# A change to a kernel

A Trainium2 kernel in raw Bass. Each change is traced through the code before it is run; then its result is given, and at the end why.

## The inputs

From the reference program:

~~~python
kernel_name = 'mk_gnn_ffn_d4_gnn_r16_c83fb4'
~~~

The reference program's inputs, by name, type and shape:

~~~text
x: float32 [3125, 256]
src: int32 [50000]
dst: int32 [50000]
edge_attr_256: float32 [50000, 256]
L0_gnn_W: float32 [256, 256]
L0_gnn_b: float32 [256]
L0_ffn_Wr: float32 [256, 8]
L0_ffn_W1s: float32 [256, 1024]
L0_ffn_b1s: float32 [1024]
L0_ffn_W2s: float32 [1024, 256]
L0_ffn_b2s: float32 [256]
L0_ffn_W1p: float32 [8, 256, 1024]
L0_ffn_b1p: float32 [8, 1024]
L0_ffn_W2p: float32 [8, 1024, 256]
L0_ffn_b2p: float32 [8, 256]
L1_gnn_W1: float32 [256, 512]
L1_gnn_b1: float32 [512]
L1_gnn_bn_gamma: float32 [512]
L1_gnn_bn_beta: float32 [512]
L1_gnn_W2: float32 [512, 256]
L1_gnn_b2: float32 [256]
L1_gnn_ln_w: float32 [256]
L1_gnn_ln_b: float32 [256]
L1_gnn_gn_w: float32 [256]
L1_gnn_gn_b: float32 [256]
L1_gnn_gn_ms: float32 [256]
L1_ffn_router_w: float32 [32, 256]
L1_ffn_router_b: float32 [32]
L1_ffn_W1: float32 [32, 256, 64]
L1_ffn_b1: float32 [32, 64]
L1_ffn_W2: float32 [32, 64, 256]
L1_ffn_b2: float32 [32, 256]
L2_gnn_W_s: float32 [256, 256]
L2_gnn_W_t: float32 [256, 256]
L2_gnn_W_attn: float32 [1, 256]
L2_gnn_W_fc: float32 [256, 256]
L2_gnn_b_fc: float32 [256]
L2_ffn_gate_w: float32 [256, 16]
L2_ffn_gate_b: float32 [16]
L2_ffn_w1: float32 [16, 256, 512]
L2_ffn_b1: float32 [16, 512]
L2_ffn_w2: float32 [16, 512, 256]
L2_ffn_b2: float32 [16, 256]
L2_ffn_gamma: float32 [256]
L2_ffn_beta: float32 [256]
L3_gnn_W: float32 [256, 256]
L3_gnn_attn_l: float32 [4, 64]
L3_gnn_attn_r: float32 [4, 64]
L3_ffn_W_fx: float32 [256, 512]
L3_ffn_b_fx: float32 [512]
L3_ffn_W_x: float32 [256, 512]
L3_ffn_b_x: float32 [512]
L3_ffn_W_slice: float32 [64, 64]
L3_ffn_b_slice: float32 [64]
L3_ffn_W_q: float32 [64, 64]
L3_ffn_W_k: float32 [64, 64]
L3_ffn_W_v: float32 [64, 64]
L3_ffn_W_out: float32 [512, 256]
L3_ffn_b_out: float32 [256]
L3_ffn_temperature: float32 [1, 8, 1, 1]
~~~

## The kernel

This version passes the check below. Parts that the changes do not touch are left out, as marked.

~~~python
from contextlib import ExitStack
import numpy as np
import concourse.bass as bass
import concourse.mybir as mybir
F32 = mybir.dt.float32
I32 = mybir.dt.int32
U32 = mybir.dt.uint32
BF16 = mybir.dt.bfloat16
F16 = mybir.dt.float16
ALU = mybir.AluOpType
ACT = mybir.ActivationFunctionType
AXX = mybir.AxisListType.X
ENG = mybir.EngineType
N = 3125
D = 256
T = 25
PT = 125
NE = 50000
EC = 391
NTE = 415
EP = 416
BIG = 1.0e30
EPS = 1e-5
class Mark:
    def __init__(self, sem, base, total, step):
        self.sem, self.base, self.total, self.step = sem, base, total, step
        self.raised = 0
    def n(self, count):
        assert 0 < count <= self.total, (count, self.total)
        return self.sem, self.base + count * self.step
# ... lines 31 to 34 left out
    def up(self):
        self.raised += 1
        assert self.raised <= self.total, self.total
        return self.sem, self.step
class Ring:
    def __init__(self, marks):
        self.marks = marks
    def up(self, k):
        return self.marks[k % len(self.marks)].up
    def n(self, k):
        return self.marks[k % len(self.marks)].n(k // len(self.marks) + 1)
class Own:
    def __init__(self, sem):
        self.sem, self.count = sem, 0
    @property
    def up(self):
        self.count += 1
        return self.sem, 1
# ... lines 53 to 55 left out
class Kit:
    def __init__(self, nc, ctx, a, out):
        self.nc, self.ctx, self.a, self.out = nc, ctx, a, out
        self.n_sems = 0
        self.spare = {"sig": [], "dma": [], "gather": []}
        self.open = []
        self.every = []
        self.bank = [ctx.enter_context(nc.psum_tensor(f"bank{i}", [128, 512], F32)) for i in range(8)]
        self.met = self.semaphore("met")
        self.own_v = Own(self.semaphore("own_v"))
        self.own_a = Own(self.semaphore("own_a"))
# ... lines 67 to 71 left out
        self.ident = self.cst[:, 0:128]
        self.tri = self.cst[:, 128:256]
        self.ones = self.cst[:, 256:384]
        self.iota = self.cst[:, 384:512]
# ... lines 76 to 79 left out
        self.idxD = sb("idxD", [128, EP], I32)
        self.eidD = sb("eidD", [128, EP], I32)
        self.locD = sb("locD", [128, EP])
# ... lines 83 to 90 left out
        self.wiD = sb("wiD", [128, EP], I32)
        self.wiS = sb("wiS", [128, EP], I32)
        self.eaB = sb("eaB", [128, D])
        self.dis = sb("dis", [128, T])
# ... lines 95 to 97 left out
        self.rs = sb("rs", [128, T])
        self.wb = sb("wb", [128, D])
        self.w_size, self.g_size = 32768, 6144
        self.big = sb("big", [128, self.w_size])
        self.small = sb("small", [128, self.g_size])
        self.w_at = self.g_at = 0
# ... lines 104 to 109 stand in the diff
        self.eaS = self.dram("eaS", [128 * (EP + T) + EC, D])
        self.ytabs = [self.dram(f"ytab{i}", [n * 128, D]) for i, n in enumerate((56, 56, 64))]
    def sb(self, name, shape, dt=F32):
        return self.ctx.enter_context(self.nc.sbuf_tensor(name, shape, dt))
    def dram(self, name, shape, dt=F32):
        return self.nc.dram_tensor(name, shape, dt, kind="Internal").ap()
    def semaphore(self, name):
        self.n_sems += 1
        return self.ctx.enter_context(self.nc.semaphore(f"{name}_{self.n_sems}"))
# ... lines 119 to 124 left out
    def g(self, cols, dt=F32):
        o = self.g_at
        self.g_at += cols
        assert self.g_at <= self.g_size, self.g_at
        x = self.small[:, o:o + cols]
        return x if dt is F32 else x.bitcast(dt)
    def mark(self, total, step=1, keep=False, kind="sig"):
        spare = self.spare[kind]
        phys = spare.pop(0) if spare and not keep else [self.semaphore(kind), 0]
        m = Mark(phys[0], phys[1], total, step)
        phys[1] += total * step
        if not keep:
            self.open.append((kind, phys))
        self.every.append(m)
        return m
    def dma(self, total=1, keep=False, kind="dma"):
        return self.mark(total, 16, keep, kind)
    def ring(self, slots, total, kind="dma", keep=False):
        return Ring([self.dma((total - r + slots - 1) // slots, keep, kind) for r in range(min(slots, total))])
# ... lines 144 to 148 left out
        at = self.loads[self.n_loads % len(self.loads)]
# ... lines 150 to 162 left out
        _, vals = self.nc.values_load_multi_w_load_instructions(
            ap, engines=(etype,), min_val=0, max_val=hi,
            skip_runtime_bounds_check_because="tile numbers are sums of comparisons, bounded by the shapes")
# ... lines 166 to 171 left out
def row_index(ix, k):
    return bass.IndirectOffsetOnAxis(ap=ix[:, k:k + 1], axis=0)
class Offsets:
    def __init__(self, K, etype, table, hi, length=EP):
        self.K, self.etype, self.table, self.hi, self.length = K, etype, table, hi, length
    def at(self, k):
        if k % 16 == 0:
            self.vals = self.K.values(self.etype, self.table[0:1, k:min(k + 16, self.length)], self.hi)
        return self.vals[k % 16]
def ln_tile(K, v, t, src, last=None):
# ... lines 182 to 184 left out
class LnStats:
    def __init__(self, K, fresh=False):
        self.K = K
        self.var, self.root = (K.mark(1) if fresh else None), K.mark(1)
    def scalar(self, a):
        K = self.K
# ... lines 191 to 194 left out
    def vector(self, v):
        K = self.K
        v.wait_ge(*self.root.n(1))
        v.reciprocal(K.rs[0:PT, :], K.sd[0:PT, :]).then_inc(*K.own_v.up)
        v.wait_ge(*K.own_v.all)
def ln_apply(K, v, t, o, src=None):
    return v.tensor_scalar(o, K.xt(t) if src is None else src, K.mv[0:PT, 2 * t:2 * t + 1], K.rs[0:PT, t:t + 1],
                           ALU.subtract, ALU.mult)
class Group:
    def __init__(self, K, n, C, TP, wt, al, slot, row):
        self.K, self.n, self.C, self.TP, self.wt, self.slot, self.row = K, n, C, TP, wt, slot, row
        self.oh = al((n * C + 1) // 2, BF16)
        self.sc = al(n * C)
        self.tot, self.pre, self.nt, self.tbe, self.off, self.cnt = (al(32) for _ in range(6))
        self.ci = al(32, I32)
        self.acc, self.tmp, self.pf, self.kf = (al(C) for _ in range(4))
        self.ki, self.pi = al(C, I32), al(C, I32)
        self.totals, self.sums, self.rows = K.mark(1), K.mark(1), K.mark(1)
    def vector(self, v, val):
        K, n, C, TP, own = self.K, self.n, self.C, self.TP, self.K.own_v
        oh, sc, tot, pre, nt, tbe, off, cnt, ci = self.oh, self.sc, self.tot, self.pre, self.nt, self.tbe, self.off, self.cnt, self.ci
        acc, tmp, pf, kf, ki, pi, wt = self.acc, self.tmp, self.pf, self.kf, self.ki, self.pi, self.wt
# ... lines 217 to 220 left out
        v.tensor_tensor(ohv, val.unsqueeze(1).broadcast_to([PT, n, C]), K.iota[0:PT, 0:n].unsqueeze(2).broadcast_to([PT, n, C]),
                        ALU.is_equal).then_inc(*own.up)
# ... lines 223 to 256 left out
        v.tensor_reduce(acc[0:PT, :], sc[0:PT, 0:n * C].rearrange("p (i c) -> p c i", c=C), AXX, ALU.add).then_inc(*own.up)
        v.wait_ge(*own.all)
        v.tensor_scalar(acc[0:PT, :], acc[0:PT, :], -1.0, None, ALU.add).then_inc(*own.up)
        v.wait_ge(*own.all)
        v.tensor_copy(self.slot, acc[0:PT, :]).then_inc(*own.up)
# ... lines 262 to 271 left out
        v.tensor_copy(self.row, tmp[0:PT, :]).then_inc(*self.rows.up)
# ... lines 273 to 288 left out
    def tensor(self, p):
        K, n, b = self.K, self.n, self.K.bank[7]
        p.wait_ge(*self.totals.n(1))
        p.matmul(b[:, 0:n], K.tri[0:PT, :], self.tot[0:PT, 0:n], start=True, stop=True)
        p.matmul(b[:, 64:64 + n], K.ones[0:PT, :], self.tot[0:PT, 0:n], start=True, stop=True).then_inc(*self.sums.up)
class Rank:
    def __init__(self, K, oh, sc, x, al):
        self.K, self.oh, self.sc, self.x = K, oh, sc, x
        self.kf, self.wf, self.lf, self.t1, self.acc = (al(EC) for _ in range(5))
        self.w16 = al((EC + 1) // 2, F16)[:, 0:EC]
        self.i1, self.slot, self.ki, self.pi = (al(EC, I32) for _ in range(4))
        self.kk, self.pf = al(EC), al(EC)
        self.tot, self.pre, self.cnt, self.nt, self.tbe, self.off, self.ends = (al(32) for _ in range(7))
        self.ci = al(32, I32)
        self.totals, self.sums = K.mark(1, keep=True), K.mark(1, keep=True)
# ... lines 304 to 306 left out
        own = self.K.own_v
# ... lines 308 to 328 left out
    def total(self, v):
        ends = self.sc[:, 0:T * EC].rearrange("p (i c) -> p i c", c=EC)[:, :, EC - 1]
        return v.tensor_copy(self.tot[:, 0:T], ends)
    def tensor(self, p):
        b = self.K.bank[7]
        p.wait_ge(*self.totals.n(1))
        p.matmul(b[:, 0:T], self.K.tri, self.tot[:, 0:T], start=True, stop=True)
        p.matmul(b[:, 64:64 + T], self.K.ones, self.tot[:, 0:T], start=True, stop=True).then_inc(*self.sums.up)
    def starts(self, v):
        own, b = self.K.own_v, self.K.bank[7]
# ... lines 339 to 357 left out
    def place(self, v, i, at):
        return v.scalar_tensor_tensor(out=self.x[:, at * EC:(at + 1) * EC], in0=self.sc[:, i * EC:(i + 1) * EC], scalar=self.off[:, i:i + 1],
                                      in1=self.ohw(i), op0=ALU.add, op1=ALU.mult)
    def slots(self, v):
        own = self.K.own_v
        v.wait_ge(*own.all)
        v.tensor_scalar(self.acc, self.acc, -1.0, None, ALU.add).then_inc(*own.up)
        v.wait_ge(*own.all)
        v.tensor_copy(self.slot, self.acc).then_inc(*own.up)
# ... lines 367 to 376 left out
        K = self.K
# ... lines 378 to 380 left out
class Sort:
    NP = 255
    NS = EC - NP
    def __init__(self, K):
        self.K = K
# ... lines 386 to 389 left out
        self.oh, self.sc = W((T * EC + 1) // 2, F16), W((T * EC + 1) // 2, F16)
        self.x = W(T * EC)
        self.at = K.w_at
        self.rank = Rank(K, self.oh, self.sc, self.x, W)
# ... lines 394 to 397 left out
        self.acc = self.x[:, 0:T * D]
# ... lines 399 to 404 left out
        self.xn, self.xT = [g(D) for _ in range(2)], [g(256) for _ in range(2)]
        self.raw, self.rawf, self.sum, self.sumI, self.locI = g(EP, I32), g(EP), W(EP), W(EP, I32), W(EP, I32)
        self.stats = LnStats(K, fresh=True)
        self.ini_d, self.preset = K.dma(), K.mark(1)
        self.keyed, self.oneh, self.deg = K.mark(1), K.mark(EC), K.mark(EC)
        self.place, self.placed = K.mark(self.NP), K.mark(self.NP)
# ... lines 411 to 416 stand in the diff
        K, a = self.K, self.K.a
        load(s, self.t_dst, self.dI, a["dst"])
        load(s, self.t_src, self.sI, a["src"])
        load(s, self.t_cst, K.cst[:, :], a["cst"])
        load(s, self.t_eps, K.epsT[:, :], a["eps"])
        load(s, self.t_lane, K.lane[:, :], a["lane"])
        load(s, self.t_tokf, K.tokf[:, :], a["tokf"])
        s.wait_ge(*self.preset.n(1))
        s.dma_start(K.recd.rearrange("(p k) f -> p (k f)", p=128), self.zero).then_inc(*self.ini_d.up)
        load(s, self.t_x, K.X[:, :].rearrange("p (t d) -> p t d", d=D), tiles(a["x"]))
        load(s, self.t_w, self.wmat, a["L0_W"])
        load(s, self.t_b, K.wb[:, :], a["L0_b"])
    def sync_tables(self, s, edges):
# ... lines 430 to 436 stand in the diff
            s.wait_ge(*self.sent.n(c))
        s.dma_start(self.raw, K.recd.rearrange("(p k) f -> p (k f)", p=128)).then_inc(*self.got.up)
        for t in range(T - 4, T):
            s.wait_ge(*self.tab.n(t))
    def vector(self, v, edges):
        K, own, r = self.K, self.K.own_v, self.rank
# ... lines 443 to 467 left out
        v.tensor_reduce(r.acc, self.x[:, 0:T * EC].rearrange("p (i c) -> p c i", c=EC), AXX, ALU.add).then_inc(*own.up)
        r.slots(v)
        v.tensor_copy(self.rowD, r.t1).then_inc(*self.rows.up)
# ... lines 471 to 473 left out
        for c in range(EC):
            if c >= 6:
                v.wait_ge(*self.deg.n(c - 5))
            v.tensor_scalar(self.ohl[c % 6][:, 0:PT], self.iota16[:, 0:PT], r.lf[:, c:c + 1], None, ALU.is_equal).then_inc(*self.oneh.up)
# ... lines 478 to 487 left out
                v.wait_ge(*self.t_lane)
            if c >= 20 and c % 14 == 6 and (c - 20) // 14 < T:
                t = (c - 20) // 14
                ln_tile(K, v, t, K.xt(t), self.stats.var if t == T - 1 else None)
        self.stats.vector(v)
# ... lines 493 to 498 stand in the diff
            if e >= 4:
                v.wait_ge(*self.placed.n(e - 3))
            v.tensor_scalar(self.ptile[e % 4], self.iota16, r.kk[:, c:c + 1], None, ALU.is_equal)
            v.tensor_scalar(self.pl[e % 4][0], self.iota16[:, 0:128], r.pf[:, c:c + 1], self.lo[:, c:c + 1], ALU.is_equal, ALU.mult)
            v.tensor_scalar(self.pl[e % 4][1], self.iota16[:, 0:128], r.pf[:, c:c + 1], self.hi[:, c:c + 1],
                            ALU.is_equal, ALU.mult).then_inc(*self.place.up)
# ... lines 505 to 515 left out
        v.tensor_scalar(K.wiD[:, :], K.wtD[:, :], 256.0, None, ALU.mult)
# ... lines 517 to 520 left out
        v.wait_ge(*self.got.n(1))
# ... lines 522 to 525 left out
        v.tensor_scalar(K.idxD[:, :], self.sumI, 7, None, ALU.logical_shift_right)
        v.tensor_scalar(self.locI, self.sumI, 127, None, ALU.bitwise_and).then_inc(*own.up)
        v.wait_ge(*own.all)
        v.tensor_scalar(K.locD[:, :], self.locI, -1.0, None, ALU.add)
    def tensor(self, p):
        K = self.K
        p.wait_ge(*self.t_cst)
        self.rank.tensor(p)
        windows = self.oh[:, 0:T * EC].rearrange("p (i c) -> p i c", c=EC)
        for c in range(EC):
            p.wait_ge(*self.oneh.n(c + 1))
            p.matmul(K.bank[6][0:PT, 0:T], self.ohl[c % 6][:, 0:PT], windows[:, :, c], start=(c == 0), stop=(c == EC - 1)).then_inc(*self.deg.up)
        p.wait_ge(*self.t_w)
        for e in range(self.NP):
# ... lines 540 to 543 left out
            if e % 10 == 7 and e // 10 < T:
# ... lines 545 to 548 left out
                p.transpose(K.bank[2 + t % 2][:, 0:PT], self.xn[t % 2][0:PT, 0:128], K.ident[0:PT, 0:PT])
                p.transpose(K.bank[2 + t % 2][:, 128:128 + PT], self.xn[t % 2][0:PT, 128:256], K.ident[0:PT, 0:PT]).then_inc(*self.flipped.up)
            if e % 10 == 2 and 1 <= e // 10 <= T:
                t = e // 10 - 1
                p.wait_ge(*self.turned.n(t + 1))
                if t >= 2:
                    p.wait_ge(*self.stored.n(t - 1))
# ... lines 556 to 579 stand in the diff
        g.wait_ge(*self.ini_d.n(1))
        for c in range(self.NS):
            if c >= 4:
                g.wait_ge(*self.sent.n(c - 4))
            if 3 <= c < 64:
                g.wait_ge(*self.deg.n(6 * (c - 2)))
            elif c >= 64:
                g.wait_ge(*self.placed.n((3 * (c - 62)) // 2))
            g.indirect_dma_start(out=K.recd, out_offset=bass.IndirectOffsetOnAxis(ap=self.rowD[:, c:c + 1], axis=0),
                                 in_=self.codeI[:, c:c + 1], in_offset=None).then_inc(*self.sent.up(c))
class SourceSort:
    def __init__(self, K, sort):
        self.K, self.sort = K, sort
        self.rank = Rank(K, sort.oh, sort.sc, sort.x[:, T * D:T * D + 2 * EC], K.W)
        self.ini = K.W(EP, I32)
        self.ini_s, self.preset, self.rows = K.dma(keep=True), K.mark(1, keep=True), K.mark(1, keep=True)
        self.of = K.W(EC)
    def sync(self, s):
        K = self.K
        s.wait_ge(*self.preset.n(1))
        s.dma_start(K.recs[0:128 * EP, :].rearrange("(p k) f -> p (k f)", p=128), self.ini).then_inc(*self.ini_s.up)
        s.wait_ge(*self.ini_s.n(1))
    def vector(self, v, step):
        K, own, r = self.K, self.K.own_v, self.rank
        if step == 8:
            v.memset(self.ini, 0).then_inc(*self.preset.up)
        if step == 12:
            r.windows(v, self.sort.sI)
        if step == 20:
            v.tensor_copy(self.of, self.sort.dI).then_inc(*own.up)
# ... lines 610 to 625 left out
        if 120 <= step < 120 + 2 * T:
# ... lines 627 to 630 left out
            elif i == 0:
                v.tensor_copy(r.acc, x).then_inc(*own.up)
            else:
                v.tensor_tensor(r.acc, r.acc, x, ALU.add).then_inc(*own.up)
        if step == 180:
# ... lines 636 to 639 left out
            v.scalar_tensor_tensor(out=K.rowS[:, :], in0=r.wf, scalar=r.kf[:, 0:1], in1=r.t1, op0=ALU.mult, op1=ALU.add).then_inc(*self.rows.up)
# ... lines 641 to 645 left out
    def tensor(self, p, step):
        if step == 92:
            self.rank.tensor(p)
class SourceScatter:
    def __init__(self, K, sort):
        self.K, self.sort = K, sort
        self.sent = K.ring(4, EC, "gather", keep=True)
        self.done = 0
    def gpsimd(self, g, count):
        K = self.K
        if self.done == 0 and count:
            g.wait_ge(*self.sort.rows.n(1))
            g.wait_ge(*self.sort.ini_s.n(1))
        for c in range(self.done, min(self.done + count, EC)):
            if c >= 4:
                g.wait_ge(*self.sent.n(c - 4))
            g.indirect_dma_start(out=K.recs, out_offset=bass.IndirectOffsetOnAxis(ap=K.rowS[:, c:c + 1], axis=0),
                                 in_=K.pkS[:, c:c + 1], in_offset=None).then_inc(*self.sent.up(c))
# ... lines 664 to 667 left out
class EdgeRows:
    NB = 5
    REST = 128 * EP
    def __init__(self, K, sort):
        self.K, self.sort = K, sort
# ... lines 673 to 679 left out
        self.got = K.ring(self.NB, EC, keep=True)
        self.put = K.ring(self.NB, EC, "gather", keep=True)
        self.g_done = self.s_done = 0
    def vector(self, v):
        K, own, r = self.K, self.K.own_v, self.sort.rank
# ... lines 685 to 702 left out
        v.scalar_tensor_tensor(out=self.rowE[:, :], in0=self.padf, scalar=self.fill, in1=r.acc, op0=ALU.mult, op1=ALU.add).then_inc(*self.indexed.up)
# ... lines 704 to 709 left out
    def blanks(self, g):
        K = self.K
        g.wait_ge(*self.indexed.n(1))
        g.wait_ge(*self.last.n(1))
        for i in range(T):
            if i >= 4:
                g.wait_ge(*self.blank.n(i - 4))
            g.indirect_dma_start(out=K.eaS, out_offset=bass.IndirectOffsetOnAxis(ap=self.gapI[:, i:i + 1], axis=0),
                                 in_=self.zero, in_offset=None).then_inc(*self.blank.up(i))
    def gpsimd(self, g, count):
        K = self.K
        for c in range(self.g_done, min(self.g_done + count, EC)):
            g.wait_ge(*self.got.n(c))
            g.indirect_dma_start(out=K.eaS, out_offset=bass.IndirectOffsetOnAxis(ap=self.rowE[:, c:c + 1], axis=0),
                                 in_=self.buf[c % self.NB], in_offset=None).then_inc(*self.put.up(c))
            self.g_done = c + 1
    def sync(self, s, count):
        K = self.K
        for c in range(self.s_done, min(self.s_done + count, EC)):
            n = min(128, NE - 128 * c)
            if c == 0:
                s.wait_ge(*self.indexed.n(1))
            if c >= self.NB:
                s.wait_ge(*self.put.n(c - self.NB))
            s.dma_start(self.buf[c % self.NB][0:n, :], K.a["ea"][128 * c:128 * c + n, :]).then_inc(*self.got.up(c))
            self.s_done = c + 1
# ... lines 736 to 740 left out
class Project:
    def __init__(self, K, n_stores, fresh=False):
        self.K = K
        self.stats = LnStats(K, fresh)
        self.xn = [K.g(D) for _ in range(2)]
        self.xT = [K.g(2 * 128) for _ in range(2)]
        self.normed, self.flipped, self.turned = K.mark(T), K.mark(T), K.mark(T)
        self.product, self.stored = K.mark(T), K.mark(n_stores)
# ... lines 749 to 752 left out
    def transpose(self, p, t):
        K = self.K
# ... lines 755 to 758 left out
        p.transpose(K.bank[t % 2][:, 128:128 + PT], self.xn[t % 2][0:PT, 128:256], K.ident[0:PT, 0:PT]).then_inc(*self.flipped.up)
    def turn(self, a, t):
        a.wait_ge(*self.flipped.n(t + 1))
        if t >= 2:
            a.wait_ge(*self.product.n(t - 1))
        a.activation(pair(self.xT[t % 2], PT), pair(self.K.bank[t % 2], PT), ACT.Copy).then_inc(*self.turned.up)
    def multiply(self, p, t, mats, width):
# ... lines 766 to 769 left out
        m.then_inc(*self.product.up)
def pair(ap, rows):
    return ap[:, 0:256].rearrange("p (c n) -> p c n", c=2)[:, :, 0:rows]
def tiles(ap):
    return ap.rearrange("(t p) d -> p t d", p=PT)
class EdgeSum:
    RG, RO, LAG = 8, 4, 3
    def __init__(self, K, acc, edge_rows=None, beside=None):
        self.K, self.acc, self.edge_rows, self.beside = K, acc, edge_rows, beside
        self.gb = [K.g(D) for _ in range(self.RG)]
        self.oh = [K.g(128) for _ in range(self.RO)]
        self.got = K.ring(self.RG, NTE, "gather")
        self.oneh, self.summed, self.added = K.mark(NTE), K.mark(NTE), K.mark(NTE)
        if edge_rows:
            self.ea = [K.g(D) for _ in range(6)]
            self.ea_in = K.ring(6, NTE)
            self.mixed, self.message = K.mark(NTE), K.mark(NTE)
    def gpsimd(self, g):
        K = self.K
        for k in range(NTE):
            if k >= self.RG:
                g.wait_ge(*self.summed.n(k - self.RG + 1))
            g.indirect_dma_start(out=self.gb[k % self.RG], out_offset=None, in_=K.tabA, in_offset=row_index(K.idxD, k)).then_inc(*self.got.up(k))
    def sync(self, s):
        if self.beside:
            self.beside.sync(s)
        if self.edge_rows:
            for k in range(NTE):
                if k >= 6:
                    s.wait_ge(*self.mixed.n(k - 5))
                s.dma_start(self.ea[k % 6], self.K.eaS[k * 128:(k + 1) * 128, :]).then_inc(*self.ea_in.up(k))
    def vector(self, v):
        K, acc = self.K, self.acc
        at = Offsets(K, ENG.DVE, K.wiD, 24 * 256)
        for i in range(1, NTE + self.LAG):
            if i <= NTE:
                k = i - 1
                if k >= self.RO:
                    v.wait_ge(*self.summed.n(k - self.RO + 1))
                v.tensor_scalar(self.oh[k % self.RO][:, 0:PT], K.iota[:, 0:PT], K.locD[:, k:k + 1], None, ALU.is_equal).then_inc(*self.oneh.up)
                if self.edge_rows:
                    gb = self.gb[k % self.RG]
                    v.wait_ge(*self.got.n(k))
                    v.wait_ge(*self.ea_in.n(k))
                    v.tensor_tensor(gb, gb, self.ea[k % 6], ALU.add).then_inc(*self.mixed.up)
            if i >= self.LAG:
                k = i - self.LAG
                rows = acc[0:PT, bass.ds(at.at(k), D)]
                v.wait_ge(*self.summed.n(k + 1))
                if k:
                    v.wait_ge(*self.added.n(k))
                v.tensor_tensor(rows, rows, K.bank[k % 4][0:PT, 0:D], ALU.add).then_inc(*self.added.up)
            if self.beside:
                self.beside.vector(v, i)
        v.wait_ge(*self.added.all)
    def scalar(self, a):
        if self.edge_rows:
            for k in range(NTE):
                gb = self.gb[k % self.RG]
                a.wait_ge(*self.mixed.n(k + 1))
                a.activation(gb, gb, ACT.Relu).then_inc(*self.message.up)
    def tensor(self, p):
        for k in range(NTE):
            p.wait_ge(*self.oneh.n(k + 1))
            if self.edge_rows:
                p.wait_ge(*self.message.n(k + 1))
            else:
                p.wait_ge(*self.got.n(k))
            if k >= 4:
                p.wait_ge(*self.added.n(k - 3))
# ... lines 840 to 845 stand in the diff
    def vector(self, v):
        K, own = self.K, self.K.own_v
        v.wait_ge(*self.t_b)
        for t in range(T):
            at = self.acc[0:PT, t * D:(t + 1) * D]
            v.scalar_tensor_tensor(out=at, in0=at, scalar=K.dis[0:PT, t:t + 1], in1=K.wb[0:PT, :], op0=ALU.mult, op1=ALU.add).then_inc(*own.up)
# ... lines 852 to 855 left out
class Moe:
    def __init__(self, K, layer, E, top, F, NT, key, router, rbias, ecols, shared=False, post=None, side=None):
        self.K, self.layer, self.E, self.top, self.F, self.NT, self.ecols, self.shared = K, layer, E, top, F, NT, ecols, shared
# ... lines 859 to 861 left out
        C = self.C
        K.w_at, K.g_at = 0, 0
# ... lines 864 to 889 left out
        if shared:
# ... lines 891 to 893 left out
            self.out2, self.added = K.mark(T), K.mark(T)
        self.normed, self.flipped, self.turned = K.mark(T), K.mark(T), K.mark(T)
        self.logits = K.mark(T)
        self.x_out = K.ring(4, T)
        K.close()
        K.g_at = kept[1]
# ... lines 900 to 907 left out
        K.g_at = kept[1]
# ... lines 909 to 916 left out
        self.rows_in = K.ring(self.RX, NT, "gather")
        self.w_in = K.ring(self.RW, NT)
# ... lines 919 to 921 left out
        self.y_out = K.ring(self.RY2, NT)
        K.close()
        K.w_at, K.g_at = (0 if top == 2 else kept[0]), kept[1]
# ... lines 925 to 942 left out
        K, a, E = self.K, self.K.a, self.E
# ... lines 944 to 964 left out
    def scores_vector(self, v):
        K, E = self.K, self.E
# ... lines 967 to 969 left out
        for i in range(T + 3):
# ... lines 971 to 975 left out
            if i >= 3 and self.shared:
# ... lines 977 to 979 left out
                v.tensor_tensor(self.ysh[0:PT, :], K.bank[5][0:PT, 0:D], K.wb[0:PT, :], ALU.add).then_inc(*self.added.up)
                v.wait_ge(*self.added.n(t + 1))
# ... lines 982 to 986 left out
        K, E, own = self.K, self.E, self.K.own_v
# ... lines 988 to 1002 left out
    def scores_flip(self, p, t):
        K = self.K
# ... lines 1005 to 1008 left out
        p.transpose(K.bank[t % 2][:, 128:128 + PT], self.xn[t % 4][0:PT, 128:256], K.ident[0:PT, 0:PT]).then_inc(*self.flipped.up)
    def scores_tensor(self, p):
        K, E, F = self.K, self.E, self.F
# ... lines 1012 to 1015 left out
        for t in range(T + 1):
# ... lines 1017 to 1035 left out
            if t >= 1 and self.shared:
# ... lines 1037 to 1039 left out
                if u:
                    p.wait_ge(*self.added.n(u))
# ... lines 1042 to 1045 left out
    def scores_scalar(self, a):
        K = self.K
# ... lines 1048 to 1050 left out
        for i in range(T + 1):
            if i >= 1 and self.shared:
                self.scores_gelu(a, i - 1, 0)
            if i < T:
# ... lines 1055 to 1057 left out
                a.activation(pair(self.xT[i % 2], PT), pair(K.bank[i % 2], PT), ACT.Copy).then_inc(*self.turned.up)
                a.wait_ge(*self.normed.n(i + 1))
                a.dma_start(K.tabA[i * PT:(i + 1) * PT, :], self.xn[i % 4][0:PT, :]).then_inc(*self.x_out.up(i))
# ... lines 1061 to 1072 left out
    def group_vector(self, v):
        K, own, top, E = self.K, self.K.own_v, self.top, self.E
# ... lines 1075 to 1080 left out
        v.tensor_copy(self.iota16, K.iota).then_inc(*own.up)
# ... lines 1082 to 1091 left out
        for c in range(self.C):
# ... lines 1093 to 1097 left out
            v.tensor_scalar(ohk[0:PT, 64:128], self.iota16[0:PT, 0:64], kf[0:PT, c:c + 1], K.tokf[:, 0:1],
                            ALU.is_equal, ALU.mult).then_inc(*self.placed.up)
# ... lines 1100 to 1124 left out
    def expert_gpsimd(self, g):
        K = self.K
        for k in range(self.NT):
            if k >= self.RX:
                g.wait_ge(*self.e_flip.n(k - self.RX + 1))
            g.indirect_dma_start(out=self.xg[k % self.RX], out_offset=None, in_=K.tabA, in_offset=row_index(self.tix, k)).then_inc(*self.rows_in.up(k))
# ... lines 1131 to 1136 left out
    def expert_vector(self, v):
        K, NT, nh, hc, nch = self.K, self.NT, self.nh, self.hc, self.nch
        at = Offsets(K, ENG.DVE, self.wi2, (self.E - 1) * nch, 64)
        v.wait_ge(*self.t_b1)
        for i in range(NT + self.LS):
            if i < NT:
# ... lines 1143 to 1145 left out
                v.tensor_copy(self.bsel[i % self.RB][0:hc, 0:nch], self.b1[0:hc, bass.ds(off, nch)]).then_inc(*self.e_bias.up)
# ... lines 1147 to 1155 left out
        K, NT, nh, nch, hc, F = self.K, self.NT, self.nh, self.nch, self.hc, self.F
        at = Offsets(K, ENG.PE, self.wiB, (self.E - 1) * self.w2, 64)
# ... lines 1158 to 1195 left out
        K, NT, nh, hc = self.K, self.NT, self.nh, self.hc
        at = Offsets(K, ENG.Activation, self.wi1, (self.E - 1) * self.ecols, 64)
# ... lines 1198 to 1225 left out
    def combine_gpsimd(self, g):
        K = self.K
        for c in range(self.C):
            if c >= self.RY:
                g.wait_ge(*self.c_row.n(c - self.RY + 1))
            g.indirect_dma_start(out=self.yr[c % self.RY], out_offset=None, in_=K.ytabs[self.layer],
                                 in_offset=row_index(self.si, c)).then_inc(*self.y_in.up(c))
    def combine_vector(self, v):
        K, own, E, top = self.K, self.K.own_v, self.E, self.top
# ... lines 1235 to 1270 left out
        K, own = self.K, self.K.own_v
# ... lines 1272 to 1280 left out
        K, own = self.K, self.K.own_v
# ... lines 1282 to 1303 left out
        K = self.K
# ... lines 1305 to 1310 left out
    def combine_tensor(self, p):
        K, E = self.K, self.E
# ... lines 1313 to 1325 left out
    def combine_scalar(self, a):
        K, E = self.K, self.E
# ... lines 1328 to 1337 left out
        K = self.K
# ... lines 1339 to 1367 left out
    def vector(self, v):
        self.scores_vector(v)
        self.K.meet(v, "v")
        self.group_vector(v)
        self.K.meet(v, "v")
        self.expert_vector(v)
        self.K.meet(v, "v")
        self.combine_vector(v)
        self.K.meet(v, "v")
# ... lines 1377 to 1385 left out
    def tensor(self, p):
        self.scores_tensor(p)
        self.K.meet(p, "p")
        self.group_tensor(p)
        self.K.meet(p, "p")
        self.expert_tensor(p)
        self.K.meet(p, "p")
        self.combine_tensor(p)
        self.K.meet(p, "p")
# ... lines 1395 to 1409 left out
class SideWork:
    def __init__(self, edges, edge_count, source, source_count):
        self.edges, self.edge_count, self.source, self.source_count = edges, edge_count, source, source_count
    def gpsimd(self, g, i):
        if self.edges:
            self.edges.gpsimd(g, self.edge_count[i])
        self.source.gpsimd(g, self.source_count[i])
    def sync(self, s, i):
        if self.edges:
            self.edges.sync(s, self.edge_count[i])
class L1Table:
    def __init__(self, K):
        K.w_at = K.g_at = 0
        self.acc, self.h1, self.h2 = K.W(T * D), K.W(4 * N), K.W(2 * N)
class L1Mlp:
    CHUNKS = [(i * 500, min(500, N - i * 500)) for i in range(7)]
    def __init__(self, K, tab, source):
        self.K, self.tab, self.source = K, tab, source
        g = K.g
        K.g_at = 0
# ... lines 1430 to 1442 left out
        self.part, self.total = K.mark(2), K.mark(2)
        self.var2, self.root2, self.scale2, self.final = K.mark(2), K.mark(2), K.mark(1), K.mark(1)
        self.back, self.out = K.mark(T), K.mark(T)
    def sync(self, s):
        a = self.K.a
        load(s, self.t_w1, self.w1, a["L1_w1"])
        load(s, self.t_w2, self.w2, a["L1_w2"])
        load(s, self.t_vec, self.vec, a["L1_vec"])
# ... lines 1451 to 1461 left out
    def tensor(self, p):
        K, acc = self.K, self.tab.acc
# ... lines 1464 to 1499 left out
        K = self.K
# ... lines 1501 to 1526 left out
        K, own = self.K, self.K.own_v
# ... lines 1528 to 1612 left out
class L2Project(Project):
    def __init__(self, K, source):
        self.source = source
        W, g = K.W, K.g
        K.w_at = K.g_at = 0
        self.ps, self.pt, self.acc = W(T * DP, BF16), W(T * DP, BF16), W(T * D)
# ... lines 1619 to 1631 left out
        self.part = [K.mark(2 * T) for _ in range(3)]
        self.got, self.tab = K.dma(), K.ring(4, T)
    def parts(self, t, i):
        return self.prj[2 * (t % 5) + i][0:PT, :], (self.ps, self.pt)[i][0:PT, t * 2 * DP:t * 2 * DP + 3 * DL]
    def gpsimd(self, g):
        for t in range(T):
            if t:
                g.wait_ge(*self.product.n(t))
            self.source.gpsimd(g, 3)
        self.source.gpsimd(g, EC)
    def sync(self, s):
        K, a = self.K, self.K.a
# ... lines 1644 to 1655 left out
        K, own = self.K, self.K.own_v
# ... lines 1657 to 1724 left out
def split_sum(K, p, z, ohT, tab, at, row, identB):
    rows = row.bitcast(BF16)
# ... lines 1727 to 1731 left out
class L2Max:
    def __init__(self, K, proj):
        self.K, self.pr = K, proj
        g = K.g
        K.w_at, K.g_at = proj.w_end, 0
        self.gb = [g(DP) for _ in range(8)]
        self.oh = [g(128) for _ in range(8)]
# ... lines 1739 to 1743 left out
        self.got = K.ring(8, NTE, "gather")
# ... lines 1745 to 1747 left out
    def sync(self, s):
        K, ps = self.K, self.pr.ps
        for t in range(T):
            if t >= 4:
                s.wait_ge(*self.sources.n(t - 4))
            s.dma_start(K.tabB[t * PT:(t + 1) * PT, 0:DP], ps[0:PT, t * 2 * DP:(t + 1) * 2 * DP].bitcast(F32)).then_inc(*self.sources.up(t))
        for t in range(T - 4, T):
            s.wait_ge(*self.sources.n(t))
    def gpsimd(self, g):
        K = self.K
        for k in range(NTE):
            if k >= 8:
                g.wait_ge(*self.z.n(k - 7))
            g.indirect_dma_start(out=self.gb[k % 8], out_offset=None, in_=K.tabT, in_offset=row_index(K.idxS, k)).then_inc(*self.got.up(k))
    def vector(self, v):
        K, pr = self.K, self.pr
# ... lines 1764 to 1793 left out
        K, pr = self.K, self.pr
# ... lines 1795 to 1815 left out
        K, pr = self.K, self.pr
        at = Offsets(K, ENG.PE, pr.wi2[0], 24 * 2 * DP)
# ... lines 1818 to 1841 left out
class L2Combine:
    def __init__(self, K, proj):
        self.K, self.pr = K, proj
        g = K.g
        K.w_at, K.g_at = proj.w_end, 0
# ... lines 1847 to 1850 left out
        self.scale, self.shift = g(32), g(32)
# ... lines 1852 to 1855 left out
    def gpsimd(self, g):
        g.memset(self.pr.acc[0:PT, :], 0.0).then_inc(*self.cleared.up)
        g.wait_ge(*self.cleared.n(1))
    def vector(self, v):
        K, pr, own = self.K, self.pr, self.K.own_v
# ... lines 1861 to 1896 left out
        K, pr = self.K, self.pr
# ... lines 1898 to 1911 left out
    def sync(self, s):
        for t in range(T):
            s.wait_ge(*self.filled.n(t + 1))
            s.dma_start(self.K.tabB[t * PT:(t + 1) * PT, DP:DP + D + 1], self.row[t % 4][0:PT, :]).then_inc(*self.out.up(t))
        for t in range(T - 4, T):
            s.wait_ge(*self.out.n(t))
class L2Sum:
    RB = 12
    def __init__(self, K, proj):
        self.K, self.pr = K, proj
        g = K.g
        K.w_at, K.g_at = proj.w_end, 0
        free = proj.ps.bitcast(F32)
        self.gb = [free[:, i * (DP + D + 1):(i + 1) * (DP + D + 1)] for i in range(self.RB)]
        self.oh = [g(128) for _ in range(7)]
        self.ohT = [g(64, BF16) for _ in range(3)]
        self.oh2 = [g(128) for _ in range(2)]
        self.sc = [g(4) for _ in range(4)]
        self.jk = g(D)
        self.got = K.ring(self.RB, NTE, "gather")
        (self.oneh, self.flipped, self.turned, self.z, self.scored, self.score, self.gap, self.expo, self.weighted,
         self.summed, self.added) = (K.mark(NTE) for _ in range(11))
    def gpsimd(self, g):
        K = self.K
        for k in range(NTE):
            if k >= self.RB:
                g.wait_ge(*self.summed.n(k - self.RB + 1))
            g.indirect_dma_start(out=self.gb[k % self.RB], out_offset=None, in_=K.tabB, in_offset=row_index(K.idxD, k)).then_inc(*self.got.up(k))
    def vector(self, v):
        K, pr = self.K, self.pr
        at = Offsets(K, ENG.DVE, K.wiD, 24 * D)
        for i in range(NTE + 7):
# ... lines 1944 to 1961 left out
            if i >= 7:
                k = i - 7
                rows = pr.acc[0:PT, bass.ds(at.at(k), D)]
# ... lines 1965 to 1975 left out
        K = self.K
# ... lines 1977 to 1993 left out
        K, pr = self.K, self.pr
        at = Offsets(K, ENG.PE, pr.wi2[1], 24 * 2 * DP)
# ... lines 1996 to 2016 left out
class L2Out:
    def __init__(self, K, proj):
        self.K, self.pr = K, proj
        K.w_at, K.g_at = proj.w_end, 0
        self.mf = K.g(2 * D)
        self.xT = [K.g(256) for _ in range(2)]
        self.t_f, self.t_b = K.ticket(), K.ticket()
        self.flipped, self.turned, self.product, self.out = (K.mark(T) for _ in range(4))
    def sync(self, s):
        a = self.K.a
        load(s, self.t_f, self.mf, a["L2_Wf"])
        load(s, self.t_b, self.K.wb[:, :], a["L2_bf"])
    def vector(self, v):
        K, own = self.K, self.K.own_v
# ... lines 2031 to 2039 left out
    def tensor(self, p):
        K, acc = self.K, self.pr.acc
# ... lines 2042 to 2059 left out
AW = D + 4
WA = D + 8
class L3Project(Project):
    def __init__(self, K):
        W, g = K.W, K.g
        K.w_at = K.g_at = 0
        self.acc, self.ft = W(T * AW), W(T * WA)
# ... lines 2067 to 2083 left out
        K, a = self.K, self.K.a
# ... lines 2085 to 2093 left out
        K, own = self.K, self.K.own_v
# ... lines 2095 to 2097 left out
        for w, scale in ((self.wi8, 24.0), (self.wiA, float(AW)), (self.wi4, 4.0)):
# ... lines 2099 to 2111 left out
        K = self.K
# ... lines 2113 to 2122 left out
        K = self.K
# ... lines 2124 to 2140 left out
class L3Max:
    RG = 8
    def __init__(self, K, proj):
        self.K, self.pr = K, proj
        g = K.g
        K.w_at, K.g_at = proj.w_end, 0
        self.oh, self.no = [g(128) for _ in range(4)], [g(64, BF16) for _ in range(4)]
        self.dg, self.tm = [g(512) for _ in range(4)], [g(4) for _ in range(4)]
        self.gb = [g(AW) for _ in range(self.RG)]
        self.got, self.kept_rows = K.ring(self.RG, NTE, "gather"), K.ring(self.RG, NTE)
        self.oneh, self.spread, self.field, self.top, self.kept = (K.mark(NTE) for _ in range(5))
    def gpsimd(self, g):
        K = self.K
        for k in range(NTE):
            if k >= self.RG:
                g.wait_ge(*self.kept_rows.n(k - self.RG))
                g.wait_ge(*self.spread.n(k - self.RG + 1))
            g.indirect_dma_start(out=self.gb[k % self.RG], out_offset=None, in_=K.tabC, in_offset=row_index(K.idxD, k)).then_inc(*self.got.up(k))
    def sync(self, s):
        K = self.K
        for k in range(NTE):
            s.wait_ge(*self.got.n(k))
            s.dma_start(K.eaS[k * 128:(k + 1) * 128, :], self.gb[k % self.RG][:, 0:D]).then_inc(*self.kept_rows.up(k))
        for k in range(NTE - self.RG, NTE):
            s.wait_ge(*self.kept_rows.n(k))
# ... lines 2166 to 2188 left out
    def scalar(self, a):
        K, pr = self.K, self.pr
        for k in range(NTE):
# ... lines 2192 to 2194 left out
            gb = self.gb[k % self.RG]
# ... lines 2196 to 2208 left out
class L3Shift:
    def __init__(self, K, proj):
        self.K, self.pr = K, proj
        K.w_at, K.g_at = proj.w_end, 0
        self.t1 = K.g(T * 4)
# ... lines 2214 to 2229 left out
class L3Sum:
    GB, RO, RG = 8, 18, 8
    def __init__(self, K, proj):
# ... lines 2233 to 2244 left out
    def sync(self, s):
        K = self.K
        for k in range(NTE):
            if k >= self.RG:
                s.wait_ge(*self.summed.n(k - self.RG + 1))
            s.dma_start(self.gb[k % self.RG][:, 0:D], K.eaS[k * 128:(k + 1) * 128, :]).then_inc(*self.got.up(k))
    def gpsimd(self, g):
        for k in range(NTE):
            rows = self.gb[k % self.RG][:, 0:D].rearrange("p (h c) -> p h c", h=4)
            g.wait_ge(*self.got.n(k))
            g.wait_ge(*self.expo.n(k // self.GB + 1))
            g.tensor_tensor(rows, rows, self.pr.EX[:, 4 * k:4 * k + 4].unsqueeze(2).broadcast_to([128, 4, 64]), ALU.mult).then_inc(*self.weighted.up)
    def vector(self, v):
        K, pr, own, GB = self.K, self.pr, self.K.own_v, self.GB
        at = Offsets(K, ENG.DVE, pr.wiA, 24 * AW)
        for i in range(NTE + 15):
# ... lines 2261 to 2289 left out
            if i >= 15:
                k = i - 15
                rows = pr.acc[0:PT, bass.ds(at.at(k), AW)]
# ... lines 2293 to 2316 left out
    def tensor(self, p):
        K, pr, GB = self.K, self.pr, self.GB
        at = Offsets(K, ENG.PE, pr.wi8, 24 * 24)
        for i in range(NTE + 13):
# ... lines 2321 to 2334 left out
            if i >= 13:
# ... lines 2336 to 2338 left out
                if k >= 4:
                    p.wait_ge(*self.added.n(k - 3))
                p.matmul(K.bank[4 + k % 4][0:PT, 0:AW], self.oh[k % self.RO][:, 0:PT], self.gb[k % self.RG], start=True, stop=True).then_inc(*self.summed.up)
class L3Elu:
    def __init__(self, K, proj):
        self.K, self.pr = K, proj
        K.w_at, K.g_at = proj.w_end, 0
        self.dn = K.g(T * 4)
        self.e1 = [K.g(D) for _ in range(3)]
        self.low, self.expo = K.mark(T), K.mark(T)
# ... lines 2349 to 2378 left out
class Slices:
    def __init__(self, K):
# ... lines 2381 to 2426 left out
    def gpsimd(self, g):
        self.K.meet(g, "g")
        self.K.meet(g, "g")
    def tensor(self, p):
# ... lines 2431 to 2443 left out
        for i in range(T + 4):
# ... lines 2445 to 2465 left out
            if i < T:
# ... lines 2467 to 2470 left out
                p.transpose(K.bank[0][:, 128:128 + PT], self.xn[i % 2][0:PT, 128:256], K.ident[0:PT, 0:PT]).then_inc(*self.flipped.up)
# ... lines 2472 to 2517 left out
    def scalar(self, a):
        K = self.K
        self.stats.scalar(a)
        for i in range(T + 2):
# ... lines 2522 to 2525 left out
            if i < T:
# ... lines 2527 to 2529 left out
                a.activation(pair(self.xT[i % 2], PT), pair(K.bank[0], PT), ACT.Copy).then_inc(*self.turned.up)
        K.meet(a, "a")
        a.wait_ge(*self.ready.n(1))
        a.activation(self.at[0:64, :], self.at[0:64, :], ACT.Exp).then_inc(*self.expa.up)
        K.meet(a, "a")
        for t in range(T):
# ... lines 2536 to 2538 left out
            a.activation(self.wT[t % 3].rearrange("p (j n) -> p j n", j=4)[:, :, 0:PT],
                         K.bank[t % 3][:, :].rearrange("p (j n) -> p j n", j=4)[:, :, 0:PT], ACT.Copy).then_inc(*self.w_turn.up)
    def vector(self, v):
# ... lines 2542 to 2624 left out
        v.tensor_tensor(atv, atv, m8.unsqueeze(2).broadcast_to([64, 8, 64]), ALU.subtract).then_inc(*self.ready.up)
# ... lines 2626 to 2645 left out
def build(nc, a, out):
    ctx = ExitStack()
    with ctx:
        K = Kit(nc, ctx, a, out)
        sort = Sort(K)
        edges = EdgeRows(K, sort)
        K.close()
# ... lines 2653 to 2659 stand in the diff
                 side=SideWork(edges, (6, 3, 36), source, (0, 2, 0)))
        l1 = L1Table(K)
        l1_sum = EdgeSum(K, l1.acc, edge_rows=edges)
        K.close()
        l1_mlp = L1Mlp(K, l1, source)
        K.close()
# ... lines 2666 to 2691 left out
        def _(v):
            sort.vector(v, edges)
            K.meet(v, "v")
            l0_sum.vector(v)
# ... lines 2696 to 2726 left out
        def _(a):
            sort.scalar(a)
# ... lines 2729 to 2859 left out
def layouts(i):
# ... lines 2861 to 2864 left out
    def rows(m):
# ... lines 2866 to 2927 left out
~~~

## The check

Each version is built for the chip and then run in the instruction-level simulator with its race detector on. The run must end, and the outputs must be finite and agree with the reference within bounds. A version can fail by a data race, a semaphore race, a deadlock, NaN or inf, wrong values, a read of memory that it has not written, or a refusal by the build. The simulator fills memory that was never written with NaN and refuses most reads of bytes that still belong to an earlier tile.

## Change 1, to the kernel above

~~~diff
--- before.py
+++ after.py
@@ -104,6 +104,7 @@
         self.recd = self.dram("recd", [128 * EP, 1], I32)
         self.recs = self.dram("recs", [128 * EP + EC, 1], I32)
         self.tabA = self.dram("tabA", [N, D])
+        self.tabP = self.dram("tabP", [N, 3 * D // 2])
         self.tabB = self.dram("tabB", [N, 386 + D + 1])
         self.tabT = self.dram("tabT", [N, 386])
         self.tabC = self.dram("tabC", [N, AW])
@@ -411,6 +412,9 @@
         self.rows = K.mark(1)
         self.root_d, self.ready = K.mark(1), K.mark(1)
         self.normed, self.flipped, self.turned, self.product, self.stored = (K.mark(T) for _ in range(5))
+        self.high, self.middle, self.less1, self.less2 = (K.mark(T) for _ in range(4))
+        self.parts = [g(3 * D // 2, BF16) for _ in range(4)]
+        self.negI = g(64, BF16)
         self.tab, self.got = K.ring(4, T), K.dma()
         self.sent = K.ring(4, self.NS, "gather")
     def sync(self, s):
@@ -430,7 +434,7 @@
         K = self.K
         for t in range(T):
             s.wait_ge(*self.stored.n(t + 1))
-            s.dma_start(K.tabA[t * PT:(t + 1) * PT, :], self.acc[0:PT, t * D:(t + 1) * D]).then_inc(*self.tab.up(t))
+            s.dma_start(K.tabP[t * PT:(t + 1) * PT, :], self.parts[t % 4][0:PT, :].bitcast(F32)).then_inc(*self.tab.up(t))
             if t < 20:
                 edges.sync(s, 2)
         for c in range(self.NS - 4, self.NS):
@@ -493,6 +497,8 @@
         v.memset(K.wtD[:, :], 0.0).then_inc(*own.up)
         v.wait_ge(*self.root_d.n(1))
         v.reciprocal(K.dis[0:PT, :], self.degs[0:PT, 0:T]).then_inc(*self.ready.up)
+        v.wait_ge(*self.ready.n(1))
+        v.tensor_tensor(K.rs[0:PT, :], K.rs[0:PT, :], K.dis[0:PT, :], ALU.mult).then_inc(*own.up)
         v.wait_ge(*own.all)
         for e in range(self.NP):
             c = self.NS + e
@@ -556,24 +562,41 @@
                 for c in range(2):
                     m = p.matmul(K.bank[4 + t % 2][0:PT, 0:D], pair(self.xT[t % 2], PT)[:, c, :], self.wmat[:, c * D:(c + 1) * D], start=(c == 0), stop=(c == 1))
                 m.then_inc(*self.product.up)
+            if e % 10 == 3 and 1 <= e // 10 <= T:
+                t = e // 10 - 1
+                p.wait_ge(*self.high.n(t + 1))
+                p.matmul(K.bank[4 + t % 2][0:PT, 0:D], self.negI[0:PT, 0:PT], self.parts[t % 4][0:PT, 0:D], start=False, stop=True, skip_group_check=True).then_inc(*self.less1.up)
+            if e % 10 == 4 and 1 <= e // 10 <= T:
+                t = e // 10 - 1
+                p.wait_ge(*self.middle.n(t + 1))
+                p.matmul(K.bank[4 + t % 2][0:PT, 0:D], self.negI[0:PT, 0:PT], self.parts[t % 4][0:PT, D:2 * D], start=False, stop=True, skip_group_check=True).then_inc(*self.less2.up)
     def scalar(self, a):
         K = self.K
         a.wait_ge(*self.t_eps)
         self.stats.scalar(a)
         a.wait_ge(*self.t_cst)
         a.wait_ge(*self.deg.all)
+        a.activation(self.negI, K.ident, ACT.Copy, scale=-1.0).then_inc(*K.own_a.up)
         a.activation(self.degs[0:PT, 0:T], K.bank[6][0:PT, 0:T], ACT.Sqrt, bias=K.ones[0:PT, 0:1]).then_inc(*self.root_d.up)
-        a.wait_ge(*self.ready.n(1))
+        a.wait_ge(*K.own_a.all)
         for i in range(T + 1):
+            if i >= 1:
+                t = i - 1
+                h, part = K.bank[4 + t % 2][0:PT, 0:D], self.parts[t % 4][0:PT, :]
+                if t >= 4:
+                    a.wait_ge(*self.tab.n(t - 4))
+                a.wait_ge(*self.product.n(t + 1))
+                a.activation(part[:, 0:D], h, ACT.Copy).then_inc(*self.high.up)
+                a.activation(self.acc[0:PT, t * D:(t + 1) * D], h, ACT.Copy)
+                a.wait_ge(*self.less1.n(t + 1))
+                a.activation(part[:, D:2 * D], h, ACT.Copy).then_inc(*self.middle.up)
+                a.wait_ge(*self.less2.n(t + 1))
+                a.activation(part[:, 2 * D:3 * D], h, ACT.Copy).then_inc(*self.stored.up)
             if i < T:
                 a.wait_ge(*self.flipped.n(i + 1))
                 if i >= 2:
                     a.wait_ge(*self.product.n(i - 1))
                 a.activation(pair(self.xT[i % 2], PT), pair(K.bank[2 + i % 2], PT), ACT.Copy).then_inc(*self.turned.up)
-            if i >= 1:
-                t = i - 1
-                a.wait_ge(*self.product.n(t + 1))
-                a.activation(self.acc[0:PT, t * D:(t + 1) * D], K.bank[4 + t % 2][0:PT, 0:D], ACT.Copy, scale=K.dis[0:PT, t:t + 1]).then_inc(*self.stored.up)
     def gpsimd(self, g):
         K = self.K
         g.wait_ge(*self.rows.n(1))
@@ -840,6 +863,51 @@
             p.matmul(self.K.bank[k % 4][0:PT, 0:D], self.oh[k % self.RO][:, 0:PT], self.gb[k % self.RG], start=True, stop=True).then_inc(*self.summed.up)
             if self.beside:
                 self.beside.tensor(p, k)
+class PartSum:
+    RG, RO, LAG = 8, 4, 3
+    def __init__(self, K, acc, beside):
+        self.K, self.acc, self.beside = K, acc, beside
+        self.gb = [K.g(3 * D // 2) for _ in range(self.RG)]
+        self.oh = [K.g(64, BF16) for _ in range(self.RO)]
+        self.got = K.ring(self.RG, NTE, "gather")
+        self.oneh, self.summed, self.added = K.mark(NTE), K.mark(NTE), K.mark(NTE)
+    def gpsimd(self, g):
+        K = self.K
+        for k in range(NTE):
+            if k >= self.RG:
+                g.wait_ge(*self.summed.n(k - self.RG + 1))
+            g.indirect_dma_start(out=self.gb[k % self.RG], out_offset=None, in_=K.tabP, in_offset=row_index(K.idxD, k)).then_inc(*self.got.up(k))
+    def sync(self, s):
+        self.beside.sync(s)
+    def vector(self, v):
+        K, acc = self.K, self.acc
+        at = Offsets(K, ENG.DVE, K.wiD, 24 * 256)
+        for i in range(1, NTE + self.LAG):
+            if i <= NTE:
+                k = i - 1
+                if k >= self.RO:
+                    v.wait_ge(*self.summed.n(k - self.RO + 1))
+                v.tensor_scalar(self.oh[k % self.RO], K.iota, K.locD[:, k:k + 1], None, ALU.is_equal).then_inc(*self.oneh.up)
+            if i >= self.LAG:
+                k = i - self.LAG
+                rows = acc[0:PT, bass.ds(at.at(k), D)]
+                v.wait_ge(*self.summed.n(k + 1))
+                if k:
+                    v.wait_ge(*self.added.n(k))
+                v.tensor_tensor(rows, rows, K.bank[k % 4][0:PT, 0:D], ALU.add).then_inc(*self.added.up)
+            self.beside.vector(v, i)
+        v.wait_ge(*self.added.all)
+    def tensor(self, p):
+        for k in range(NTE):
+            parts = self.gb[k % self.RG].bitcast(BF16)
+            p.wait_ge(*self.oneh.n(k + 1))
+            p.wait_ge(*self.got.n(k))
+            if k >= 4:
+                p.wait_ge(*self.added.n(k - 3))
+            for c in range(3):
+                m = p.matmul(self.K.bank[k % 4][:, 0:D], self.oh[k % self.RO], parts[:, c * D:(c + 1) * D], start=(c == 0), stop=(c == 2))
+            m.then_inc(*self.summed.up)
+            self.beside.tensor(p, k)
 class L0Out:
     def __init__(self, K, acc, t_b):
         self.K, self.acc, self.t_b = K, acc, t_b
@@ -2653,7 +2721,7 @@
         K.w_at, K.g_at = sort.at, 0
         sort_s = SourceSort(K, sort)
         source = SourceScatter(K, sort_s)
-        l0_sum = EdgeSum(K, sort.acc, beside=sort_s)
+        l0_sum = PartSum(K, sort.acc, sort_s)
         l0_out = L0Out(K, sort.acc, sort.t_b)
         K.close()
         m0 = Moe(K, 0, 8, 2, 1024, 56, "L0_", "L0_wr", "L0_br", 4096, shared=True, post=post_add,
~~~

### Trace

1. The hunks, in order.
- Kit: new DRAM `tabP` [3125, 384] F32.
- Sort init: marks `high, middle, less1, less2` of 25 each; `parts`, four buffers of 384 F32 columns (768 BF16); `negI`, 64 columns (128 BF16).
- Sync tables: stores `parts[t % 4]` into `tabP` instead of `acc` into `tabA`.
- Vector: after `dis`, `K.rs` is multiplied by `K.dis` in place.
- Tensor: two BF16 matmuls per tile into bank 4 + t%2, at e%10 of 3 and 4.
- Scalar: makes `negI`, drops the wait on `ready`, and moves evacuation before the turn; each tile has four reads of its bank.
- `PartSum`: replaces the first `EdgeSum`, gathers `tabP`, and runs three BF16 matmuls per edge tile into banks 0 to 3.
- Build: uses `PartSum(K, sort.acc, sort_s)`.

2. Scaling. `stats.vector` ends with a wait on `own_v.all`, so `rs` is complete. `v.wait_ge(*self.ready.n(1))` covers `dis`. The product increments `own_v`, and `v.wait_ge(*own.all)` follows before the loop. Scaling a normalised row by `dis` commutes with the right-hand weight product, so the projection already carries `dis`. The scalar engine no longer reads `dis` here, so dropping its `ready` wait loses no needed order.

3. Is `negI` written before PE reads it? The activation writes 128 x 128 BF16 and increments `own_a`. Scalar then waits `own_a.all`, and only afterwards issues the `high` activation. PE waits `high.n(t + 1)`. This chain closes it. Both matmul operands are BF16, K is 125 and the output is 125 x 256 fp32, which is 1 KiB of one bank.

4. Accumulation for t=0. At e=12, c=0 starts bank 4 and c=1 adds. At e=13, `start=False` subtracts the high part, and e=14 subtracts the middle one. The t=1 group starts in bank 5 at e=22; bank 4 restarts at e=32 for t=2. The Trainium skill's PSUM page says a matmul without the first flag adds where the bit is set, and activations do not alter the bits. The values are h, h-high, h-high-middle, as intended.

5. Now the reads of bank 4 for t=0, in scalar order:
`a.activation(part[:, 0:D], h, ACT.Copy).then_inc(*self.high.up)`
`a.activation(self.acc[0:PT, t * D:(t + 1) * D], h, ACT.Copy)`
`a.wait_ge(*self.less1.n(t + 1))`
The first raises `high` to 1 on completion. PE waits only `high.n(1)` and then writes the same 125 x 256 elements of bank 4 at e=13. What orders the second activation's read before that write? It has no increment. The wait on `less1` stands after it and is satisfied by the write itself, so it orders nothing the needed way. `product.n(1)` was raised by the earlier matmul. The other waits PE meets at e=13 concern placement; part of that block is left out, but `high`, the mark tying this write to scalar's reads, is raised before the `acc` copy. The next scalar increment is `middle`, which itself waits for `less1`, and so cannot guard the write.

6. A middle trip, t=12, has bank 4 again: `high` reaches 13, PE at e=133 writes, and the `acc` copy reads h unguarded. The last, t=24, is bank 4 at e=253, below NP=255, with the same pair. Could PE always arrive late? At t=0 PE may already be waiting on `high`, and then the write starts just as the second activation starts. The Trainium skill's PSUM page says TensorE write against ScalarE read of one bank and quadrant is a collision, and must be guarded by semaphore. A wrong read would put h-high, or a mix, into `acc`.

7. Later reads. The `middle` activation follows `less1`, and PE waits `middle` before less2. The last activation follows `less2`. A product for t+2 must wait for `stored` by `p.wait_ge(*self.stored.n(t - 1))`, which at t=2 asks count 1. These close.

8. Reuse of `parts`. At t=4 the slot of t=0 is rewritten after `tab.n(0)`, and its PE reads have raised `less2`. This is ordered, but it introduces a new dependence. Sync after each table store calls `edges.sync(s, 2)`; at t=0 its c=5 waits `put.n(0)`. Thus `tab(1)` follows a scatter by gpsimd. Scalar at t=5 needs `tab.n(1)` before `high` 6, which PE needs at e=63. `Sort.gpsimd` at c=135 needs `placed` 109 (3*73//2). If the edge scatter runs after the sort scatter, a cycle arises: PE at 63 waits scalar, scalar waits tab(1), sync waits put(0), gpsimd waits placed 109. The calls that place `edges.gpsimd` and `edges.vector` are left out, so this remains likely rather than shown.

9. `PartSum`. `oh` is 128 BF16 columns, written in full. `gb` holds 384 F32, or 768 BF16, so three slices of 256 are exact. At k=8 the gather waits `summed.n(1)`, the last of the three matmuls for k=0. At k=4 PE waits `added.n(1)` before starting bank 0. `oh` at k=4 waits `summed.n(1)`. The last k=414 uses slot 6 and bank 2. Pad rows have `locD` -1 and select nothing. All `tabP` rows are stored: 25 x 125 = 3125, and the last four ring slots are awaited.

10. Space. Sort's small region grows by 4*384 + 64 = 1600 columns against 6144. Its other allocations are partly left out, so the total cannot be formed.

11. Ranking. The unguarded `acc` copy against the less1 matmul exists on every tile and is met first at e=13. The possible cycle comes only at e=63 and rests on unseen calls. The forecast is a race report on PSUM bank 4, between scalar's read for `acc` and PE's subtraction.

Verdict before the run: it fails with a data race (chance of passing: 4 in 100).

### Result

The version failed with a data race.

~~~text
PsumBankConflict: PSUM bank conflict (core 0): PE WRITE(bank4) and the earlier Activation READ(bank4) both use PSUM bank 4, partitions 0-31, and nothing orders them: the earlier instruction is Activation instruction #6 and engine PE is only synchronized with Activation instructions through #5.
Prior Instruction I-47962 : ACT Activation out=[dt.float32@big_set+10558:[[32768, 125], [1, 256]]] in=[dt.float32@bank4_set:[[512, 125], [1, 256]], 0, 1, 0] func=ActivationFunctionType.Copy 
Current Instruction I-67840 :  PE Matmult wait:S[sig_35]>=1 out=[dt.float32@bank4_set:[[512, 125], [1, 256]]] in=[dt.bfloat16@small_set+8256:[[12288, 125], [1, 256]], dt.bfloat16@small_set+11328:[[12288, 125], [1, 125]]] start_tensor_calc=False stop_tensor_calc=True tile_size=(128, 128) tile_position=(0, 0)  update:S[sig_37]++1
~~~

## Trying a fix

Step 5 found it: Activation #6 is the `acc` read of bank 4, `high` covers only #5, and `sig_35`>=1 releases PE's subtraction. `high` must follow both reads. Step 8's likely cycle needs the table stores freed from `edges.sync`, so that moves behind them.

~~~diff
--- before.py
+++ after.py
@@ -436,6 +436,5 @@
             s.wait_ge(*self.stored.n(t + 1))
             s.dma_start(K.tabP[t * PT:(t + 1) * PT, :], self.parts[t % 4][0:PT, :].bitcast(F32)).then_inc(*self.tab.up(t))
-            if t < 20:
-                edges.sync(s, 2)
+        edges.sync(s, 40)
         for c in range(self.NS - 4, self.NS):
             s.wait_ge(*self.sent.n(c))
@@ -587,6 +586,6 @@
                     a.wait_ge(*self.tab.n(t - 4))
                 a.wait_ge(*self.product.n(t + 1))
+                a.activation(self.acc[0:PT, t * D:(t + 1) * D], h, ACT.Copy)
                 a.activation(part[:, 0:D], h, ACT.Copy).then_inc(*self.high.up)
-                a.activation(self.acc[0:PT, t * D:(t + 1) * D], h, ACT.Copy)
                 a.wait_ge(*self.less1.n(t + 1))
                 a.activation(part[:, D:2 * D], h, ACT.Copy).then_inc(*self.middle.up)
~~~

Scalar's queue is in order, so `high` now covers the `acc` read as well as its own. All 25 table stores depend only on `stored`, so `tab` can release `parts` without gpsimd; the same 40 edge loads still precede the `sent` waits. No space is added. The remaining risk lies in left-out waits that may expect the earlier edge loads, or in a fault in `PartSum` that the race hid. Chance of passing: 84 in 100.

The patched version passed the check.

The run confirms the order: `high` now follows both reads, and PE's subtraction waits for it. That cures the fault by supplying the one missing order and adds no wait on bank 4; it was not run on a chip. The move of `edges.sync` was a guess at left-out calls that no run tested alone, so neither step 8's cycle nor its cure is proven. It gives up the 40 edge loads' place between the table stores. No other printed place shows the slip.

## Why change 1 failed

The deciding rule is in the Trainium skill's PSUM page: a TensorE write and a ScalarE read of one bank and quadrant need a semaphore between them. The page also calls ScalarE's queue strict FIFO, so an increment on the last read covers the earlier one.

Before the change each tile's bank had one scalar read, which raised `stored` itself, and PE's next write there came two tiles later.

By that page, a real overlap raises `PSUM_COLLISION` and mostly returns wrong data; a copy that runs after the matmul stores h minus its high part in `acc`. A chip can be harmed (not run).

The trace in hindsight. The forecast was right, and step 5 decided it. Recounted: tiles 0, 12 and 24 meet the write at e=13, 133 and 253; gpsimd's c=135 needs `placed` 109; the small region grows by 1600 columns. Step 8 rested on left-out calls and said so; its words "after each table store" hold only for `t < 20`, which does not touch its chain. No run settles its cycle: the first stopped at the race, and the patched version, which keeps `a.wait_ge(*self.tab.n(t - 4))`, moves the edge loads behind all table stores, so sync no longer waits for `put` between them. Step 10 could form no total; the build got past it, since the simulator reported the fault.

To carry over. When one engine reads a PSUM bank several times and another engine then accumulates into it, check that the increment awaited before that write follows the completion of the last read, as one raised by that read, by a later instruction on the reading engine's own datapath or by an explicit drain behind it does, and not only that of an earlier read.
